# Convolution, windowed attention and top-2 expert layer over eight sequences

A Trainium2 kernel in raw Bass, and a series of changes to it. Each change is traced through the code, then its result is given.

Each batch passes through a strided convolution with normalisation, grouped-query attention with a tanh soft cap and a window, and a router that picks two of eight experts per token. The batches run as software-pipelined turns: in turn `b` the engines attend batch `b`, prepare batch `b + 1` and finish batch `b - 1`, all by hand-placed semaphores whose counts are computed from the batch index. PE cycles three PSUM banks for its general jobs (`filled`, `drained`), ScalarE and VectorE split results into high and low parts, and Pool does elementwise work, divides by the softmax sums and scatters rows by indirect DMA into `xs`. After the last batch, sync finishes padding `xs` (`pad_done`), waits for every scatter, and loads 128-row tiles for the expert matmuls. Pool scatters the gated results into `ys`, from which the output is formed.

## The inputs

The reference program's inputs, by name, type and shape:

~~~text
x: float32 [8, 750, 256]
L0_tok_conv_w: float32 [256, 256, 2]
L0_tok_conv_b: float32 [256]
L0_tok_ln_gamma: float32 [256]
L0_tok_ln_beta: float32 [256]
L0_attn_Wq: float32 [1024, 256]
L0_attn_Wk: float32 [256, 256]
L0_attn_Wv: float32 [256, 256]
L0_attn_Wo: float32 [256, 1024]
L0_ffn_wg1: float32 [256, 64]
L0_ffn_bg1: float32 [64]
L0_ffn_wg2: float32 [64, 8]
L0_ffn_w_in: float32 [8, 256, 512]
L0_ffn_w_out: float32 [8, 512, 256]
~~~

## The kernel

This version passes the check below. Parts that the changes do not touch are left out, as marked.

~~~python
import concourse.bass as bass
from concourse import mybir
from contextlib import ExitStack
F32 = mybir.dt.float32
F32R = mybir.dt.float32r
I32 = mybir.dt.int32
U32 = mybir.dt.uint32
ALU = mybir.AluOpType
ACT = mybir.ActivationFunctionType
AX = mybir.AxisListType
BATCHES, FRAMES, DM = 8, 750, 256
SEQ = FRAMES // 2
P = 128
TT = -(-SEQ // P)
LAST = SEQ - (TT - 1) * P
QW = SEQ + SEQ % 2
TOK = BATCHES * SEQ
HEADS, KV, HD = 16, 4, 64
PAIRS = HEADS // 2
WINDOW = 256
SOFTCAP = 30.0
SCALE = HD ** -0.5
EPS = 1e-5
EXPERTS, HID, TOPK, GATE = 8, 512, 2, 64
CAP = TOK + P
ROW = DM + 2
FT = (TOK * TOPK + EXPERTS * (P - 1)) // P
NOWHERE = EXPERTS * CAP
OFF = 1 << 20
UNROLL = 6
HALVES = (slice(0, HID // 2), slice(HID // 2, HID))
EARLY_EXPERTS = 4
assert FT % UNROLL == 0 and TT == 3 and SEQ <= WINDOW + P
W0, W1, W2 = QW, QW - P, QW - 2 * P
REG = W0 + W2
assert REG == 2 * W1 and REG <= 512
LAG = 2
NP_ = 4
NR = 4
SR = 8
SW = QW // SR
assert QW % SR == 0
QKV = [f"q{j}" for j in range(PAIRS)] + ["k0", "k1", "v0", "v1", "v2"]
WO = ["w0", "w1", "w2"]
XT = ["xt0", "xt1", "xt2"]
CV = ["cv0", "cv1", "cv2"]
X2T = ["x2t0", "x2t1"]
XNT = ["xnt0", "xnt1"]
RK = ["tri", "tot"]
def jobs_of(back, front, attention=True):
    out = list(QKV) if attention else []
    out += WO if back else []
    out += XT + CV if front else []
    out += X2T + ["g", "l"] if back else []
    out += RK if back else []
    out += XNT if front else []
    return out
PER_TURN = len(jobs_of(True, True))
assert PER_TURN % 3 == 0
PROLOGUE = XT + CV + XNT
FIRST_JOB = PER_TURN - len(PROLOGUE) - len(jobs_of(False, True))
class Turn:
    def __init__(self, b):
        self.b = b
        self.attention = not (isinstance(b, int) and b in (-1, BATCHES))
        self.back = not (isinstance(b, int) and b <= 0)
        self.front = not (isinstance(b, int) and b >= BATCHES - 1)
        if isinstance(b, int) and b == -1:
            names, self.base = PROLOGUE, FIRST_JOB
        elif isinstance(b, int) and b == 0:
            names, self.base = jobs_of(False, True), FIRST_JOB + len(PROLOGUE)
        elif isinstance(b, int) and b == BATCHES:
            names, self.base = jobs_of(True, False, False), PER_TURN * (BATCHES - 1) + len(jobs_of(True, False))
        else:
            names, self.base = jobs_of(True, self.front), b * PER_TURN
        start = 0 if not isinstance(self.base, int) else self.base % 3
        self.local = {name: k for k, name in enumerate(names)}
        self.bank_start = start
    def bank(self, name):
        return (self.bank_start + self.local[name]) % 3
    def before(self, name):
        return self.base + (self.local[name] - FIRST_JOB)
    def upto(self, name):
        return self.base + (self.local[name] - FIRST_JOB + 1)
def turns(engine_loop, body):
    body(Turn(0))
    body(Turn(1))
    with engine_loop(2, BATCHES - 1) as b:
        body(Turn(b))
    body(Turn(BATCHES - 1))
def front_done(b):
    return Turn(b).base - FIRST_JOB
def recip_uses(n, p):
    per_batch = PAIRS // NR
    if isinstance(n, int):
        return n // PAIRS * per_batch + p // NR + 1
    return (n - p) // NR + (p // NR + 1)
def sent(b):
    return b * (16 * TOPK * TT)
class Link:
    def __init__(self, sem, engine):
        self.sem, self.engine, self.n = sem, engine, 0
    def __call__(self, instruction):
        instruction.then_inc(self.sem, 1)
        self.n = self.n + 1
        self.engine.wait_ge(self.sem, self.n)
def build(nc, x, conv_w, conv_b, gamma, beta, wq, wk, wv, wo, wg1, bg1, wg2, w_in, w_out, xs, ys, rs_dram, out):
    ctx = ExitStack()
    with ctx:
        def sem(name):
            return ctx.enter_context(nc.semaphore(name))
        def sb(stack, name, shape, dt=F32):
            return stack.enter_context(nc.sbuf_tensor(name, shape, dt))
# ... lines 114 to 233 left out
        ps = ctx.enter_context(nc.psum_tensor("ps", [P, 8, 512], F32))
        S_BANK, O_BANK, G_BANK = 0, 3, 5
# ... lines 236 to 297 left out
        block = ctx.enter_context(nc.Block())
        def general(turn, name, width=512):
            return ps[:, G_BANK + turn.bank(name), 0:width]
        def h_tile(b, t):
            return h_all[:, bass.ds((b * TT + t) * DM, DM)]
        def h_batch(b):
            return h_all[:, bass.ds(b * (TT * DM), TT * DM)].rearrange("p (t d) -> p t d", t=TT)
        stage = prob[:, :, :].rearrange("p n c -> p (n c)")
        ST_CONV, ST_Q = 0, 4 * DM
        ST_KV = ST_Q + 2 * HEADS * HD
        @block.sync
        def _(sp):
            def load_x(b):
                sp.dma_start(x_sb[:, 0:TT - 1, :],
                             x[bass.ds(b, 1), 0:(TT - 1) * P, :].rearrange("a (t p) f -> p (a t) f", p=P)
                             ).then_inc(x_in, 16)
                sp.dma_start(x_sb[0:LAST, TT - 1, :],
                             x[bass.ds(b, 1), (TT - 1) * P:SEQ, :].rearrange("a p f -> p (a f)")).then_inc(x_in, 16)
            sp.wait_ge(consts, 1)
            load_x(0)
            sp.dma_start(stage[:, ST_CONV:ST_Q].rearrange("p (c o) -> p c o", c=4),
# ... lines 319 to 325 left out
            sp.dma_start(wo_sb[:, :, :], wo.rearrange("(c p) o -> p c o", p=P)).then_inc(weights_in[2], 16)
            sp.dma_start(wg1_sb[:, :, :], wg1.rearrange("(c p) o -> p c o", p=P)).then_inc(weights_in[2], 16)
            sp.dma_start(wg2_sb[:, :], wg2).then_inc(weights_in[2], 16)
            sp.dma_start(bg1_sb[:, :], bg1.rearrange("(g a) -> g a", a=1)).then_inc(weights_in[2], 16)
            def next_x(b):
                sp.wait_ge(drained, Turn(b - 2).upto(XT[-1]))
                sp.wait_ge(x_summed, b)
                load_x(b)
            next_x(1)
            sp.wait_ge(consts, 3)
            sp.dma_start(xs[NOWHERE:NOWHERE + P, :], pad_rows[:, :]).then_inc(pad_done, 16)
            def spread_sums(n, slot):
                sp.wait_ge(raised[0], n + 1)
                sp.dma_start(sums[0:SR, slot, :], ring[64:65, slot, 0, :]).then_inc(sums_in[slot], 16)
                sp.wait_ge(raised[1], n + 1)
                sp.dma_start(sums[SR:2 * SR, slot, :], ring[0:1, slot, 1, :]).then_inc(sums_in[slot], 16)
            def spread_recip(n, slot, uses):
                sp.wait_ge(rsums_ready, n + 1)
                sp.dma_start(rs_dram[slot, :, :].rearrange("s (r c) -> (s r) c", r=SR),
                             rsums[:, slot, :]).then_inc(rsums_out, 16)
                sp.wait_ge(rsums_out, (n + 1) * 16)
                for half in range(2):
                    sp.dma_start(recip[64 * half:64 * half + 64, slot, :],
                                 rs_dram[slot, half, :].partition_broadcast(64)).then_inc(recip_in[slot], 16)
            def turn_loads(b, load):
                for p in range(PAIRS):
                    n = b * PAIRS + p
                    spread_sums(n, p % NR)
                    spread_recip(n, p % NR, None)
                    if p == 1 and load:
                        load()
            turn_loads(0, lambda: next_x(2))
            with sp.Fori(3, BATCHES) as loaded:
                turn_loads(loaded - 2, lambda: next_x(loaded))
            turn_loads(BATCHES - 2, None)
            turn_loads(BATCHES - 1, None)
            last = Turn(BATCHES)
            sp.wait_ge(filled, last.upto("w2"))
            sp.wait_ge(drained, last.upto("w2"))
            def load_expert(e):
                for half, w in enumerate((w_in, w_out)):
                    if e >= 2:
                        sp.wait_ge(exp_lo, 2 * (e - 2) + half + 1)
                    c = 2 if half == 0 else 4
                    sp.dma_start(raw[:, e % 2, half, :].rearrange("p (c o) -> p c o", c=c),
                                 w[e, :, :].rearrange("(c p) o -> p c o", p=P)).then_inc(raw_in[e % 2][half], 16)
            for e in range(EARLY_EXPERTS):
                load_expert(e)
            sp.wait_ge(pad_ready, 1)
            for e in range(EXPERTS):
                row = sp.value_load(padi[0:1, e:e + 1], min_val=0, max_val=NOWHERE - P)
                sp.dma_start(xs[bass.ds(row, P), :], pad_rows[:, :]).then_inc(pad_done, 16)
            sp.wait_ge(table_ready, 1)
            sp.wait_ge(pad_done, 16 * (EXPERTS + 1))
            sp.wait_ge(scattered, sent(BATCHES))
            def load_rows(j, u, reuse):
                row = sp.value_load(table[0:1, 1, bass.ds(j, 1)], min_val=0, max_val=NOWHERE)
                if reuse is not None:
                    sp.wait_ge(y_out[u % 3], reuse)
                sp.dma_start(xt_rows[:, u, :], xs[bass.ds(row, P), :]).then_inc(rows_in[u], 16)
            for u in range(UNROLL):
                load_rows(u, u, None)
            for e in range(EARLY_EXPERTS, EXPERTS):
                load_expert(e)
            with sp.Fori(1, FT // UNROLL) as i:
                for u in range(UNROLL):
                    load_rows(i * UNROLL + u, u, i * 32 - 16 + 16 * (u // 3))
# ... lines 393 to 397 left out
                             ys[b * SEQ:b * SEQ + (TT - 1) * P, :].rearrange("(t p) f -> p t f", p=P)
                             ).then_inc(fin_loaded[b], 16)
                sp.dma_start(fin_in[0:LAST, b, TT - 1, :],
                             ys[b * SEQ + (TT - 1) * P:(b + 1) * SEQ, :]).then_inc(fin_loaded[b], 16)
        @block.gpsimd
        def _(pool):
            g = nc.gpsimd
            link = Link(pool_link, pool)
            def tick(before):
                pool.wait_ge(ticked, before + 1)
                g.tensor_tensor(tick_pool[:, :], eps_c[0:1, 0:1], eps_c[0:1, 0:1], ALU.add).then_inc(ticked, 1)
            g.memset(x_sb[:, TT - 1, :], 0.0).then_inc(consts, 1)
            g.memset(tick_pool[:, :], 0.0).then_inc(ticked, 1)
            g.memset(eps_c[:, :], EPS)
            g.memset(minus_half[:, :], -0.5)
            link(g.memset(ident[:, :], 0.0))
            g.affine_select(out=ident[:, :], in_=ident[:, :], compare_op=ALU.not_equal, fill=1.0, base=0,
                            pattern=[[-1, P]], channel_multiplier=1).then_inc(consts, 1)
            def other_constants():
                g.memset(ones_m[:, :], 1.0)
                g.memset(before_m[:, :], 1.0)
                g.memset(causal[:, :], 1.0)
# ... lines 420 to 446 left out
                g.affine_select(out=beyond[:, TT - 1, :], in_=beyond[:, TT - 1, :], compare_op=ALU.is_ge,
                                fill=float(OFF), base=LAST - 1, pattern=[[0, TOPK]], channel_multiplier=-1
                                ).then_inc(consts, 1)
            def rstd(which, mv, ve, r, count):
                pool.wait_ge(var_ready[which], count)
                link(g.tensor_tensor(ve[:, :], mv[:, :, 1], eps_c[:, :], ALU.add))
                g.tensor_tensor(r[:, :], ve[:, :], minus_half[:, :], ALU.pow).then_inc(rstd_ready[which], 1)
            def front_sum(b):
                pool.wait_ge(x_in, 32 * (b + 1))
                if not isinstance(b, int) or b > 0:
                    pool.wait_ge(z_ready, b)
                g.tensor_tensor(xsum[:, :, :], x_sb[:, :, 0:DM], x_sb[:, :, DM:2 * DM], ALU.add
                                ).then_inc(x_summed, 1)
                pool.wait_ge(x_summed, b + 1)
                g.tensor_tensor(xsum[:, :, :], xsum[:, :, :],
                                bias2[:, :].unsqueeze(1).to_broadcast([P, TT, DM]),
                                ALU.add).then_inc(xsum_ready, 1)
            def front_affine(b):
                pool.wait_ge(z_ready, b + 1)
                link(g.tensor_tensor(xsum[:, :, :], y_sb[:, :, :],
                                     gamma_b[:, :].unsqueeze(1).to_broadcast([P, TT, DM]), ALU.mult))
                g.tensor_tensor(h_batch(b), xsum[:, :, :],
                                beta_b[:, :].unsqueeze(1).to_broadcast([P, TT, DM]),
                                ALU.add).then_inc(h1_ready, 1)
            def front(b):
                rstd(0, mv1, ve1, rstd1, b + 1)
                front_affine(b)
                rstd(1, mv2, ve2, rstd2, b + 1)
            def dispatch(b):
                pool.wait_ge(slots_ready, b + 1)
                pool.wait_ge(copy_ready, b + 1)
                tick(b)
                for t in range(TT):
                    for k in range(TOPK):
                        g.indirect_dma_start(
                            out=xs, out_offset=bass.IndirectOffsetOnAxis(ap=slot[:, t, k:k + 1], axis=0),
                            in_=payload[:, k, t, :], in_offset=None,
                            bounds_check=EXPERTS * CAP - 1, oob_is_err=False).then_inc(scattered, 16)
            def divide(n, p):
                slot = p % NR
                pool.wait_ge(recip_in[slot], recip_uses(n, p) * 32)
                for half in range(2):
                    rows = slice(64 * half, 64 * half + 64)
                    last = g.tensor_tensor(ot[rows, p, :], ring[rows, slot, half, :], recip[rows, slot, :], ALU.mult)
                last.then_inc(normed, 1)
            pool.wait_ge(consts_in, 48)
            link(g.tensor_tensor(bias2[:, :], bias2[:, :], bias2[:, :], ALU.add))
            front_sum(0)
            other_constants()
            front(0)
            def turn(tn):
                b = tn.b
                first = b * PAIRS
                if tn.front:
                    front_sum(b + 1)
                if tn.back:
                    rstd(2, mv3, ve3, rstd3, b)
                if tn.front:
                    rstd(0, mv1, ve1, rstd1, b + 2)
                    front_affine(b + 1)
                    pool.wait_ge(h1_ready, b + 2)
                else:
                    pool.wait_ge(rstd_ready[2], b)
                if not isinstance(b, int) or b > 1:
                    pool.wait_ge(scattered, sent(b - 1))
                divide(first, 0)
                if tn.front:
                    pool.wait_ge(normed, first + 1)
                    rstd(1, mv2, ve2, rstd2, b + 2)
                    pool.wait_ge(rstd_ready[1], b + 2)
                for p in range(1, PAIRS):
                    divide(first + p, p)
                pool.wait_ge(normed, first + PAIRS)
                if tn.back:
                    dispatch(b - 1)
            loop_links = 4
            turn(Turn(0))
            turn(Turn(1))
            base = link.n
            with pool.Fori(2, BATCHES - 1) as b:
                link.n = (b - 2) * loop_links + base
                turn(Turn(b))
            link.n = base + loop_links * (BATCHES - 3)
            turn(Turn(BATCHES - 1))
            rstd(2, mv3, ve3, rstd3, BATCHES)
            dispatch(BATCHES - 1)
            def scatter(j_done, u, fresh):
                pool.wait_ge(fy_done, j_done)
                tick(j_done + (BATCHES - 1))
                g.indirect_dma_start(
                    out=ys.rearrange("t (k d) -> (t k) d", k=TOPK),
                    out_offset=bass.IndirectOffsetOnAxis(ap=xt_rows[:, u, DM:DM + 1].bitcast(I32), axis=0),
                    in_=y_rows[:, u % 3, :], in_offset=None,
                    bounds_check=TOPK * TOK - 1, oob_is_err=False).then_inc(y_out[u % 3], 16)
            with pool.Fori(0, FT // UNROLL) as i:
                for u in range(UNROLL):
                    scatter(i * UNROLL + (u + 1), u, False)
        @block.scalar
        def _(act):
            s = nc.scalar
            F = ACT.Copy
            for src, dst in ((conv_b, bias2), (gamma, gamma_b), (beta, beta_b)):
                act.dma_start(dst[:, :], src.partition_broadcast(P)).then_inc(consts_in, 16)
            act.wait_ge(weights_in[0], 16)
            s.activation(cwh[:, :, :].rearrange("p c o -> p (c o)"), stage[:, ST_CONV:ST_Q], F
                         ).then_inc(split_hi, 1)
            def hi(tn, name, dst, width, src=None):
                act.wait_ge(filled, tn.upto(name))
                s.activation(dst, general(tn, name, width) if src is None else src, F).then_inc(hi_done, 1)
            def xt_hi(tn):
                for t in range(TT):
                    hi(tn, XT[t], xth[:, t, :], 512)
            def xnt_hi(tn):
                for c in range(2):
                    hi(tn, XNT[c], xnh[:, c, :], TT * P)
            xt_hi(Turn(-1))
            act.wait_ge(weights_in[1], 48)
            s.activation(wqh[:, :, :].rearrange("p c o -> p (c o)"), stage[:, ST_Q:ST_KV], F).then_inc(split_hi, 1)
            s.activation(wkvh[:, :, :, :].rearrange("p w c o -> p (w c o)"),
                         stage[:, ST_KV:ST_KV + 4 * KV * HD], F).then_inc(split_hi, 1)
            xnt_hi(Turn(-1))
            def raise_a(n, p):
                act.wait_ge(pv_done, 2 * n + 1)
                if not isinstance(n, int) or n >= NR:
                    act.wait_ge(normed, n - (NR - 1))
                s.activation(ring[:, p % NR, 0, :], ps[:, O_BANK, 0:QW], F).then_inc(raised[0], 1)
            def turn(tn):
                b = tn.b
                for j in range(PAIRS):
                    hi(tn, f"q{j}", qh[:, j, :], QW)
                    if j in (3, 7) and not (isinstance(b, int) and b == 0):
                        pair = PAIRS - LAG + (j == 7)
                        raise_a((b - 1) * PAIRS + pair, pair)
                for c in range(2):
                    act.wait_ge(filled, tn.upto(f"k{c}"))
                    if isinstance(b, int) and b == 0 and c == 0:
                        act.wait_ge(kv_clear, 1)
                    src = general(tn, f"k{c}", TT * P)
                    s.activation(kh[0:64, 2 * c, :], src[0:64, :], F)
                    s.activation(kh[64:128, 2 * c + 1, :], src[64:128, :], F).then_inc(hi_done, 1)
                for p in range(PAIRS):
                    n = b * PAIRS + p
                    if p == 0 and isinstance(b, int) and b == 0:
                        act.wait_ge(split_lo, 3)
                    act.wait_ge(scores, n + 1)
                    if not (isinstance(b, int) and b == 0 and p < NP_):
                        act.wait_ge(pv_done, 2 * n + (2 - 2 * NP_))
                    buf = prob[:, p % NP_, :]
                    s.activation(buf.rearrange("p (r c) -> p r c", r=3), ps[:, S_BANK:S_BANK + 3, 0:REG],
                                 ACT.Tanh, scale=SCALE / SOFTCAP).then_inc(capped, 1)
                    act.wait_ge(capped, n + 1)
                    s.activation(buf, buf, ACT.Exp, scale=SOFTCAP).then_inc(exped, 1)
                    if p >= LAG:
                        raise_a(n - LAG, p - LAG)
                    if p == 1 and tn.front:
                        xt_hi(tn)
                    if p == 3 and tn.back:
                        copy_rows(b - 1)
                    if p == 4 and tn.back:
                        gate(tn)
                    if p == 5 and tn.back:
                        router_exp(b - 1)
                    if p == 6 and tn.front:
                        xnt_hi(tn)
            def copy_rows(b):
                act.wait_ge(xn2_ready, b + 1)
                s.activation(payload[:, 1, :, 0:DM], payload[:, 0, :, 0:DM], F).then_inc(copy_ready, 1)
            def gate(tn):
                act.wait_ge(filled, tn.upto("g"))
                s.activation(gate_t[:, :], general(tn, "g", TT * P)[0:GATE, :], ACT.Gelu,
                             bias=bg1_sb[:, 0:1]).then_inc(gate_ready, 1)
            def router_exp(b):
                act.wait_ge(shift_ready, b + 1)
                s.activation(expd[:, :, :], shifted[:, :, :], ACT.Exp).then_inc(expd_ready, 1)
            turns(act.Fori, turn)
            def expert_hi(e):
                for half, dst in enumerate((wih, woh)):
                    act.wait_ge(raw_in[e % 2][half], 16 * (e // 2 + 1))
                    s.activation(dst[:, e * 1024:(e + 1) * 1024], raw[:, e % 2, half, :], F).then_inc(exp_hi, 1)
            last = Turn(BATCHES)
# ... lines 627 to 633 left out
            for e in range(2, EXPERTS):
                expert_hi(e)
            def fx_high(n, u):
                act.wait_ge(fx_filled, n + 1)
                s.activation(fxh[:, u % 2, :], ps[:, u % 2, 0:2 * P], F).then_inc(fx_hi, 1)
            def gelu(n, u):
                act.wait_ge(fh_filled, n + 1)
                s.activation(act_h[:, u % 2, :], ps[:, 2 + u % 2, :], ACT.Gelu).then_inc(gelued, 1)
            def ft_high(n, u):
                for half, cols in enumerate(HALVES):
                    act.wait_ge(ft_filled, n * 2 + (half + 1))
                    s.activation(fhh[:, u % 2, cols], ps[:, 4 + half, 0:HID // 2], F).then_inc(ft_hi, 1)
            def six(base, more):
                for u in range(UNROLL):
                    j = base + u
                    ft_high(j, u)
                    if more or u + 1 < UNROLL:
                        gelu(j + 1, u + 1)
                    if more or u + 2 < UNROLL:
                        fx_high(j + 2, u + 2)
            fx_high(0, 0)
            fx_high(1, 1)
            gelu(0, 0)
            with act.Fori(0, FT // UNROLL - 1) as i:
                six(i * UNROLL, True)
            six(FT - UNROLL, False)
            for b in range(BATCHES):
                act.wait_ge(fin_ready, b + 1)
                act.dma_start(out[b, 0:(TT - 1) * P, :].rearrange("(t p) f -> p t f", p=P),
                              fin_in[:, b, 0:TT - 1, 0:DM]).then_inc(fin_stored, 16)
                act.dma_start(out[b, (TT - 1) * P:SEQ, :], fin_in[0:LAST, b, TT - 1, 0:DM]
                              ).then_inc(fin_stored, 16)
            act.wait_ge(fin_stored, 32 * BATCHES)
        @block.vector
        def _(dve):
            v = nc.vector
            link = Link(dve_link, dve)
            def tick():
                return v.memset(tick_dve[:, :], 0.0)
            def split_low(dst_lo, src, hi_ap, count):
                dve.wait_ge(split_hi, count)
                v.tensor_tensor(dst_lo, src, hi_ap.bitcast(F32), ALU.subtract).then_inc(split_lo, 1)
            split_low(cwl[:, :, :].rearrange("p c o -> p (c o)"), stage[:, ST_CONV:ST_Q],
                      cwh[:, :, :].rearrange("p c o -> p (c o)"), 1)
            def lo(tn, name, dst, hi_ap, width, nth):
                dve.wait_ge(hi_done, nth)
                v.tensor_tensor(dst, general(tn, name, width), hi_ap.bitcast(F32),
                                ALU.subtract).then_inc(drained, 1)
            def hi_count(b, k):
                return b * 15 + (5 + k)
            def xt_lo(tn, first):
                for t in range(TT):
                    lo(tn, XT[t], xtl[:, t, :], xth[:, t, :], 512, first + t + 1)
            def xnt_lo(tn, first):
                for c in range(2):
                    lo(tn, XNT[c], xnl[:, c, :], xnh[:, c, :], TT * P, first + c + 1)
            def moments(src, mv, which, st):
                tick()
                for t in range(TT):
                    last = v.bn_stats(st[:, t, :], src(t))
                link(last)
                tick()
                for t in range(TT):
                    last = v.bn_aggr(mv[:, t, :], st[:, t, :])
                last.then_inc(var_ready[which], 1)
# ... lines 699 to 706 left out
            def norm(dst, src, mv, r, which, count, done):
                dve.wait_ge(rstd_ready[which], count)
                for t in range(TT):
                    last = v.tensor_scalar(dst(t), src(t), mv[:, t, 0:1], r[:, t:t + 1], ALU.subtract, ALU.mult)
                last.then_inc(done, 1)
            def front_norm(b):
                norm(lambda t: y_sb[:, t, :], lambda t: y_sb[:, t, :], mv1, rstd1, 0, b + 1, z_ready)
            def front_moments(b):
                dve.wait_ge(h1_ready, b + 1)
                moments(lambda t: h_tile(b, t), mv2, 1, stats)
            def front_xn(b):
                norm(lambda t: xn[:, t, :], lambda t: h_tile(b, t), mv2, rstd2, 1, b + 1, xn_ready)
            def residual(tn, b):
                for t in range(TT):
                    dve.wait_ge(filled, tn.upto(WO[t]))
                    v.tensor_tensor(h_tile(b, t), general(tn, WO[t], DM), h_tile(b, t), ALU.add
                                    ).then_inc(drained, 1)
                dve.wait_ge(drained, tn.upto(WO[TT - 1]))
                moments(lambda t: h_tile(b, t), mv3, 2, stats3)
            def back_xn(b):
                if not isinstance(b, int) or b > 0:
                    dve.wait_ge(scattered, sent(b))
                norm(lambda t: payload[:, 0, t, 0:DM], lambda t: h_tile(b, t), mv3, rstd3, 2, b + 1, xn2_ready)
            def x2t_copy(tn):
                for c in range(2):
                    dve.wait_ge(filled, tn.upto(X2T[c]))
                    v.tensor_copy(x2t[:, c, :], general(tn, X2T[c], TT * P)).then_inc(drained, 1)
            def shift(tn, b):
                dve.wait_ge(filled, tn.upto("l"))
                src = general(tn, "l", TT * EXPERTS).rearrange("p (t e) -> p t e", t=TT)
                link(v.tensor_reduce(mx[:, :, :], src, AX.X, ALU.max))
# ... lines 738 to 782 left out
            def raise_b(n, p):
                dve.wait_ge(pv_done, 2 * n + 2)
                if not isinstance(n, int) or n >= NR:
                    dve.wait_ge(normed, n - (NR - 1))
                v.tensor_copy(ring[:, p % NR, 1, :], ps[:, O_BANK + 1, 0:QW]).then_inc(raised[1], 1)
            def invert(n, p):
                slot_ = p % NR
                dve.wait_ge(sums_in[slot_], recip_uses(n, p) * 32)
                v.reciprocal(rsums[:, slot_, :], sums[:, slot_, :]).then_inc(rsums_ready, 1)
# ... lines 792 to 816 left out
            xnt_lo(first, 3)
            dve.wait_ge(consts, 3)
            dve.wait_ge(kv_clear, 1)
            def qkv_low(tn):
# ... lines 821 to 841 left out
                if not (isinstance(b, int) and b == 0):
                    invert((b - 1) * PAIRS + PAIRS - 1, PAIRS - 1)
            def turn(tn):
                b = tn.b
                qkv_low(tn)
                for p in range(PAIRS):
                    n = b * PAIRS + p
                    if p == 6 and tn.back:
                        choose(b - 1)
                    mask(n, p)
                    if p >= LAG:
                        raise_b(n - LAG, p - LAG)
                    if p == 1 and tn.back:
                        residual(tn, b - 1)
                    if p == 1 and tn.front:
                        xt_lo(tn, hi_count(b, PAIRS + 2))
                    if p == 2:
                        if tn.back:
                            back_xn(b - 1)
                        if tn.front:
                            conv_add(tn, b + 1)
                    if p == 3:
                        if tn.front:
                            front_norm(b + 1)
                        if tn.back:
                            x2t_copy(tn)
                    if p == 4 and tn.front:
                        front_moments(b + 1)
                    if p == 5:
                        if tn.front:
                            front_xn(b + 1)
                        if tn.back:
                            shift(tn, b - 1)
                    if p == 6:
                        if tn.back:
                            slots(tn, b - 1)
                        if tn.front:
                            xnt_lo(tn, hi_count(b, PAIRS + 5))
                    if p >= LAG:
                        invert(n - LAG, p - LAG)
            def expert_lo(e):
                for half, (dst, high) in enumerate(((wil, wih), (wol, woh))):
                    dve.wait_ge(exp_hi, 2 * e + half + 1)
                    v.tensor_tensor(dst[:, e * 1024:(e + 1) * 1024], raw[:, e % 2, half, :],
                                    high[:, e * 1024:(e + 1) * 1024].bitcast(F32), ALU.subtract
                                    ).then_inc(exp_lo, 1)
            turn(Turn(0))
            turn(Turn(1))
            start = link.n
            with dve.Fori(2, BATCHES - 1) as b:
                link.n = (b - 2) * LINKS + start
                turn(Turn(b))
            link.n = start + LINKS * (BATCHES - 3)
            before_last = link.n
            turn(Turn(BATCHES - 1))
            assert link.n - before_last == LINKS - 2, (link.n, before_last, LINKS)
            last_turn = Turn(BATCHES)
            last_pair = BATCHES * PAIRS - 1
            raise_b(last_pair - 1, PAIRS - 2)
            raise_b(last_pair, PAIRS - 1)
            invert(last_pair - 1, PAIRS - 2)
            invert(last_pair, PAIRS - 1)
# ... lines 904 to 932 left out
            v.tensor_copy(table[:, 0, :], expf[:, :])
            link(v.scalar_tensor_tensor(rowh[:, :], past[:, :], float(NOWHERE), rowg[:, :], ALU.mult, ALU.add))
            link(v.tensor_scalar(rowh[:, :], rowh[:, :], float(NOWHERE), None, ALU.min))
            v.tensor_copy(table[:, 1, :], rowh[:, :]).then_inc(table_ready, 1)
            for e in range(2, EXPERTS):
                expert_lo(e)
            def fx_low(n, u):
                dve.wait_ge(fx_hi, n + 1)
                v.tensor_tensor(fxl[:, u % 2, :], ps[:, u % 2, 0:2 * P], fxh[:, u % 2, :].bitcast(F32),
                                ALU.subtract).then_inc(fx_lo, 1)
            def ft_low(n, u):
                for half, cols in enumerate(HALVES):
                    dve.wait_ge(ft_hi, n * 2 + (half + 1))
                    v.tensor_tensor(fhl[:, u % 2, cols], ps[:, 4 + half, 0:HID // 2], fhh[:, u % 2, cols].bitcast(F32),
                                    ALU.subtract).then_inc(ft_lo, 1)
            def gated(n, u, reuse):
                if reuse is not None:
                    dve.wait_ge(y_out[u % 3], reuse)
                dve.wait_ge(fy_filled, n + 1)
                v.tensor_scalar(y_rows[:, u % 3, :], ps[:, 6 + u % 2, 0:DM], xt_rows[:, u % UNROLL, DM + 1:ROW],
                                None, ALU.mult).then_inc(fy_done, 1)
            def six(i, base, head, more):
                for u in range(UNROLL):
                    j = base + u
                    ft_low(j, u)
                    if more or u + 2 < UNROLL:
                        fx_low(j + 2, u + 2)
                    gated(j, u, None if head and u < 3 else i * 32 + (16 * (u // 3)))
# ... lines 961 to 974 left out
        def _(pe):
            t_ = nc.tensor
            def claim(tn, name):
                n = tn.before(name)
                if not isinstance(n, int):
                    pe.wait_ge(drained, n - 2)
                elif n >= 3:
                    pe.wait_ge(drained, n - 2)
            def three(out_ap, terms):
                steps = [(a, c) for ah, al, ch, cl in terms for a, c in ((ah, ch), (ah, cl), (al, ch))]
                for i, (a, c) in enumerate(steps):
                    last = t_.matmul(out_ap, a, c, start=(i == 0), stop=(i == len(steps) - 1))
                return last
            def transposes(tn):
                for t in range(TT):
                    claim(tn, XT[t])
                    dst = general(tn, XT[t])
                    for c in range(4):
                        last = t_.transpose(dst[:, c * P:(c + 1) * P], x_sb[:, t, c * P:(c + 1) * P], ident[:, :])
                    last.then_inc(filled, 1)
            def conv(tn, first):
                for t in range(TT):
                    claim(tn, CV[t])
# ... lines 998 to 1057 left out
            def output(tn, b):
                pe.wait_ge(normed, (b + 1) * PAIRS)
                for t in range(TT):
                    claim(tn, WO[t])
# ... lines 1062 to 1075 left out
            def router_hidden(tn, b):
                claim(tn, "g")
                pe.wait_ge(drained, tn.upto(X2T[1]))
                for c in range(2):
                    last = t_.matmul(general(tn, "g", TT * P)[0:GATE, :], wg1_sb[:, c, :], x2t[:, c, :],
                                     start=(c == 0), stop=(c == 1))
                last.then_inc(filled, 1)
            def router_logits(tn, b):
                claim(tn, "l")
                pe.wait_ge(gate_ready, b + 1)
                for t in range(TT):
                    last = t_.matmul(general(tn, "l")[:, t * EXPERTS:(t + 1) * EXPERTS],
                                     gate_t[:, t * P:(t + 1) * P], wg2_sb[:, :], start=True, stop=True)
                last.then_inc(filled, 1)
            def counts(tn, b):
                pe.wait_ge(chosen_ready, b + 1)
                for name, m in (("tri", before_m), ("tot", ones_m)):
                    claim(tn, name)
                    t_.matmul(general(tn, name, TT * EXPERTS), m[:, :],
                              chosen[:, :, :].rearrange("p t e -> p (t e)"), start=True, stop=True
                              ).then_inc(filled, 1)
            first = Turn(-1)
            pe.wait_ge(consts, 2)
            pe.wait_ge(x_in, 32)
            transposes(first)
# ... lines 1101 to 1103 left out
            pe.wait_ge(split_lo, 3)
            pe.wait_ge(consts, 3)
            def turn(tn):
                b = tn.b
                project(tn)
                for p in range(PAIRS):
                    n = b * PAIRS + p
                    if p == 0:
                        pe.wait_ge(drained, tn.upto("v2"))
                    score(n, p)
                    if p >= LAG:
                        values(n - LAG, p - LAG)
                    if p == 1 and tn.back:
                        pe.wait_ge(weights_in[2], 64)
                        output(tn, b - 1)
                    if p == 1 and tn.front:
                        pe.wait_ge(x_in, 32 * (b + 2))
                        transposes(tn)
                    if p == 2 and tn.front:
                        conv(tn, False)
                    if p == 3 and tn.back:
                        x2_transposes(tn, b - 1)
                    if p == 4 and tn.back:
                        router_hidden(tn, b - 1)
                    if p == 5 and tn.back:
                        router_logits(tn, b - 1)
                    if p == 6:
                        if tn.back:
                            counts(tn, b - 1)
                        if tn.front:
                            xn_transposes(tn, b + 1)
# ... lines 1135 to 1151 left out
            def up(n, u, e):
                pe.wait_ge(fx_lo, n + 1)
                if not isinstance(n, int) or n >= 2:
                    pe.wait_ge(gelued, n - 1)
                three(ps[:, 2 + u % 2, :],
                      [(fxh[:, u % 2, c * P:(c + 1) * P], fxl[:, u % 2, c * P:(c + 1) * P],
                        wih[:, bass.ds(e * 1024 + c * HID, HID)], wil[:, bass.ds(e * 1024 + c * HID, HID)])
                       for c in range(2)]).then_inc(fh_filled, 1)
            def h_transposes(n, u):
                pe.wait_ge(gelued, n + 1)
                for half in range(2):
                    if not isinstance(n, int) or n >= 1:
                        pe.wait_ge(ft_lo, n * 2 + (half - 1))
                    for c in (2 * half, 2 * half + 1):
                        last = t_.transpose(ps[:, 4 + half, c % 2 * P:(c % 2 + 1) * P],
                                            act_h[:, u % 2, c * P:(c + 1) * P], ident[:, :])
                    last.then_inc(ft_filled, 1)
            def down(n, u, e):
                if not isinstance(n, int) or n >= 2:
                    pe.wait_ge(fy_done, n - 1)
                dst = ps[:, 6 + u % 2, 0:DM]
                for half in range(2):
                    pe.wait_ge(ft_lo, n * 2 + (half + 1))
                    for c in (2 * half, 2 * half + 1):
                        cols = slice(c * P, (c + 1) * P)
                        at = bass.ds(e * 1024 + c * DM, DM)
                        t_.matmul(dst, fhh[:, u % 2, cols], woh[:, at], start=(c == 0), stop=False)
                        t_.matmul(dst, fhh[:, u % 2, cols], wol[:, at], start=False, stop=False)
                        last = t_.matmul(dst, fhl[:, u % 2, cols], woh[:, at], start=False, stop=(c == 3))
                last.then_inc(fy_filled, 1)
            def expert_of(j):
                e = pe.value_load(table[0:1, 0, bass.ds(j, 1)], min_val=0, max_val=EXPERTS - 1)
                pe.wait_ge(exp_lo, e * 2 + 2)
                return e
            def six(i, base, more):
                e = expert_of(base)
                for u in range(UNROLL):
                    j = base + u
                    h_transposes(j, u)
                    if more or u + 1 < UNROLL:
                        after = expert_of(j + 1)
                        up(j + 1, u + 1, after)
                    if more or u + 2 < UNROLL:
                        row_transposes(j + 2, u + 2, i if u + 2 < UNROLL else i + 1)
                    down(j, u, e)
                    e = after
# ... lines 1198 to 1205 left out
LINKS = 19
def kernel(x, L0_tok_conv_w, L0_tok_conv_b, L0_tok_ln_gamma, L0_tok_ln_beta, L0_attn_Wq, L0_attn_Wk, L0_attn_Wv,
# ... lines 1208 to 1211 left out
    def paired(w):
        w = np.asarray(w).reshape(2, 2, HEADS // KV, HD, -1)
        return w.transpose(0, 2, 1, 3, 4).reshape(HEADS * HD, -1)
# ... lines 1215 to 1232 left out
    args = [nc.dram_tensor(n, a.shape, mybir.dt.from_np(a.dtype), kind="ExternalInput").ap()
            for n, a in arrays.items()]
    xs = nc.dram_tensor("expert_rows", (NOWHERE + P, ROW), F32).ap()
    ys = nc.dram_tensor("gated_rows", (TOK, TOPK * DM), F32).ap()
    out = nc.dram_tensor("out", (BATCHES, SEQ, DM), F32, kind="ExternalOutput").ap()
    rs_dram = nc.dram_tensor("sum_reciprocals", (NR, 2, QW), F32).ap()
# ... lines 1239 to 1242 left out
~~~

## The check

Each version is built for the chip and then run in the instruction-level simulator with its race detector on. The run must end, and the outputs must be finite and agree with the reference within bounds. A version can fail by a data race (a PSUM bank conflict among them), a semaphore race, a deadlock, NaN or inf, wrong values, a read of memory that it has not written, or a refusal by the build. The simulator fills memory that was never written with NaN and refuses most reads of bytes that still belong to an earlier tile.

## Change 1, to the kernel above

~~~diff
--- before.py
+++ after.py
@@ -514,19 +514,21 @@
                     pool.wait_ge(normed, first + 1)
                     rstd(1, mv2, ve2, rstd2, b + 2)
                     pool.wait_ge(rstd_ready[1], b + 2)
-                for p in range(1, PAIRS):
+                for p in range(1, 5):
+                    divide(first + p, p)
+                if tn.back:
+                    pool.wait_ge(normed, first + 5)
+                    dispatch(b - 1)
+                for p in range(5, PAIRS):
                     divide(first + p, p)
                 pool.wait_ge(normed, first + PAIRS)
-                if tn.back:
-                    dispatch(b - 1)
             loop_links = 4
             turn(Turn(0))
-            turn(Turn(1))
             base = link.n
-            with pool.Fori(2, BATCHES - 1) as b:
-                link.n = (b - 2) * loop_links + base
+            with pool.Fori(1, BATCHES - 1) as b:
+                link.n = (b - 1) * loop_links + base
                 turn(Turn(b))
-            link.n = base + loop_links * (BATCHES - 3)
+            link.n = base + loop_links * (BATCHES - 2)
             turn(Turn(BATCHES - 1))
             rstd(2, mv3, ve3, rstd3, BATCHES)
             dispatch(BATCHES - 1)
~~~

The change moves `dispatch(b - 1)` on Pool between the fifth and sixth `divide` of a turn, behind a `normed` wait, and rolls Pool's `Turn(1)` into its loop. Two things are to be checked: whether `slots_ready` and `copy_ready` can arrive without the three later divides, and whether `link.n` and the `scattered` and `ticked` waits hold the right values when `b` is 1.

VectorE calls `slots(tn, b - 1)` at `p == 6`, ahead of that pass's `invert` of pair 4, whose reciprocal the fifth divide needs. Its `raise_b` there asks for `normed` at `first + 1`. ScalarE calls `copy_rows(b - 1)` at `p == 3`, where `raise_a` asks for `first - 2`. Neither signal needs divides 5 to 7.

At `b` equal to 1, `link.n` is `base`, the full turn makes four links, and six trips leave `base + loop_links * 6`. The `scattered` wait asks for 0, and `tick(0)` asks for the 1 that the memset gave. These counts hold.

What follows `dispatch` does not. Its six indirect DMAs read `slot` over 128 partitions and will raise `scattered` by 96. `divide(first + 5, 5)` waits only for `recip_in`, and its second half starts at partition 64, where other Q7 cores read than for a 128-partition instruction. The Trainium skill, page "GPSIMD Engine Reference", says consecutive Pool instructions are no barrier between cores. Two cores can read the same partitions at once: a data race.

Verdict: it fails with a data race.

Result: the version failed with a data race.

~~~text
RaceCondition: Serialization hazard (Pool instruction with Q7 core 4 reading SBUF partitions 64-79 then Pool instruction with Q7 core 0 reading SBUF partitions 64-79): the earlier instruction completes at semaphore $149 >= 96 and engine Pool has only waited for $149 >= 0 when the current instruction issues; two Q7 cores both reading, or both writing, the same 16 SBUF partitions at the same time can corrupt data and hang the Pool engine (seen on trn2 hardware). Make the Pool engine wait for the earlier instruction's completion before it issues the current one.
Earlier instruction:
[cut]
~~~

## Change 2, to the kernel above

~~~diff
--- before.py
+++ after.py
@@ -84,8 +84,7 @@
         return self.base + (self.local[name] - FIRST_JOB + 1)
 def turns(engine_loop, body):
     body(Turn(0))
-    body(Turn(1))
-    with engine_loop(2, BATCHES - 1) as b:
+    with engine_loop(1, BATCHES - 1) as b:
         body(Turn(b))
     body(Turn(BATCHES - 1))
 def front_done(b):
@@ -95,8 +94,6 @@
     if isinstance(n, int):
         return n // PAIRS * per_batch + p // NR + 1
     return (n - p) // NR + (p // NR + 1)
-def sent(b):
-    return b * (16 * TOPK * TT)
 class Link:
     def __init__(self, sem, engine):
         self.sem, self.engine, self.n = sem, engine, 0
@@ -332,8 +329,6 @@
                 sp.wait_ge(x_summed, b)
                 load_x(b)
             next_x(1)
-            sp.wait_ge(consts, 3)
-            sp.dma_start(xs[NOWHERE:NOWHERE + P, :], pad_rows[:, :]).then_inc(pad_done, 16)
             def spread_sums(n, slot):
                 sp.wait_ge(raised[0], n + 1)
                 sp.dma_start(sums[0:SR, slot, :], ring[64:65, slot, 0, :]).then_inc(sums_in[slot], 16)
@@ -355,8 +350,8 @@
                     if p == 1 and load:
                         load()
             turn_loads(0, lambda: next_x(2))
-            with sp.Fori(3, BATCHES) as loaded:
-                turn_loads(loaded - 2, lambda: next_x(loaded))
+            with sp.Fori(1, BATCHES - 2) as b:
+                turn_loads(b, lambda: next_x(b + 2))
             turn_loads(BATCHES - 2, None)
             turn_loads(BATCHES - 1, None)
             last = Turn(BATCHES)
@@ -371,13 +366,14 @@
                                  w[e, :, :].rearrange("(c p) o -> p c o", p=P)).then_inc(raw_in[e % 2][half], 16)
             for e in range(EARLY_EXPERTS):
                 load_expert(e)
+            sp.dma_start(xs[NOWHERE:NOWHERE + P, :], pad_rows[:, :]).then_inc(pad_done, 16)
             sp.wait_ge(pad_ready, 1)
             for e in range(EXPERTS):
                 row = sp.value_load(padi[0:1, e:e + 1], min_val=0, max_val=NOWHERE - P)
                 sp.dma_start(xs[bass.ds(row, P), :], pad_rows[:, :]).then_inc(pad_done, 16)
             sp.wait_ge(table_ready, 1)
             sp.wait_ge(pad_done, 16 * (EXPERTS + 1))
-            sp.wait_ge(scattered, sent(BATCHES))
+            sp.wait_ge(scattered, 16 * TOPK * TT * BATCHES)
             def load_rows(j, u, reuse):
                 row = sp.value_load(table[0:1, 1, bass.ds(j, 1)], min_val=0, max_val=NOWHERE)
                 if reuse is not None:
@@ -404,10 +400,10 @@
             g = nc.gpsimd
             link = Link(pool_link, pool)
             def tick(before):
-                pool.wait_ge(ticked, before + 1)
+                if not isinstance(before, int) or before > 0:
+                    pool.wait_ge(ticked, before)
                 g.tensor_tensor(tick_pool[:, :], eps_c[0:1, 0:1], eps_c[0:1, 0:1], ALU.add).then_inc(ticked, 1)
             g.memset(x_sb[:, TT - 1, :], 0.0).then_inc(consts, 1)
-            g.memset(tick_pool[:, :], 0.0).then_inc(ticked, 1)
             g.memset(eps_c[:, :], EPS)
             g.memset(minus_half[:, :], -0.5)
             link(g.memset(ident[:, :], 0.0))
@@ -508,7 +504,7 @@
                 else:
                     pool.wait_ge(rstd_ready[2], b)
                 if not isinstance(b, int) or b > 1:
-                    pool.wait_ge(scattered, sent(b - 1))
+                    pool.wait_ge(scattered, 16 * TOPK * TT * (b - 1))
                 divide(first, 0)
                 if tn.front:
                     pool.wait_ge(normed, first + 1)
@@ -521,12 +517,11 @@
                     dispatch(b - 1)
             loop_links = 4
             turn(Turn(0))
-            turn(Turn(1))
             base = link.n
-            with pool.Fori(2, BATCHES - 1) as b:
-                link.n = (b - 2) * loop_links + base
+            with pool.Fori(1, BATCHES - 1) as b:
+                link.n = (b - 1) * loop_links + base
                 turn(Turn(b))
-            link.n = base + loop_links * (BATCHES - 3)
+            link.n = base + loop_links * (BATCHES - 2)
             turn(Turn(BATCHES - 1))
             rstd(2, mv3, ve3, rstd3, BATCHES)
             dispatch(BATCHES - 1)
@@ -725,7 +720,7 @@
                 moments(lambda t: h_tile(b, t), mv3, 2, stats3)
             def back_xn(b):
                 if not isinstance(b, int) or b > 0:
-                    dve.wait_ge(scattered, sent(b))
+                    dve.wait_ge(scattered, 16 * TOPK * TT * b)
                 norm(lambda t: payload[:, 0, t, 0:DM], lambda t: h_tile(b, t), mv3, rstd3, 2, b + 1, xn2_ready)
             def x2t_copy(tn):
                 for c in range(2):
@@ -886,12 +881,11 @@
                                     high[:, e * 1024:(e + 1) * 1024].bitcast(F32), ALU.subtract
                                     ).then_inc(exp_lo, 1)
             turn(Turn(0))
-            turn(Turn(1))
             start = link.n
-            with dve.Fori(2, BATCHES - 1) as b:
-                link.n = (b - 2) * LINKS + start
+            with dve.Fori(1, BATCHES - 1) as b:
+                link.n = (b - 1) * LINKS + start
                 turn(Turn(b))
-            link.n = start + LINKS * (BATCHES - 3)
+            link.n = start + LINKS * (BATCHES - 2)
             before_last = link.n
             turn(Turn(BATCHES - 1))
             assert link.n - before_last == LINKS - 2, (link.n, before_last, LINKS)
~~~

The change rolls `Turn(1)` into the engine loops, reindexes sync's loop, inlines `sent`, drops the `tick_pool` memset, and moves the `xs[NOWHERE:NOWHERE + P, :]` pad write after the early `load_expert` calls. Two things are to be checked: whether every link count and wait in the loops is right at `b` equal to 1, and whether `pad_rows` is ordered before its DMA without the `consts` wait.

A symbolic `Turn(b)` has `back` and `front` true and base `b * PER_TURN`. `PER_TURN` is 30, so at 1 it gives base 30 and bank start 0, as integer `Turn(1)` does. A full turn makes four links on Pool and `LINKS`, 19, on VectorE. Both loops start from the count after `Turn(0)`, run six trips and leave with `BATCHES - 2` times the links of a full turn added to it. At 1 the `scattered` waits ask for 0. Sync's trips 1 to 5 load batches 3 to 7. Each `tick` has exactly `before` ticks ahead of it, so dropping the memset matches dropping the `+ 1`.

The pad DMA needs `consts` at 3. PE executes `pe.wait_ge(consts, 3)` before its first turn, when `filled` can hold only the eight prologue jobs. Sync reaches the moved DMA after `sp.wait_ge(filled, last.upto("w2"))`, which is 234, so `consts` had reached 3. Nine pad DMAs still give 144, and `dispatch`'s `bounds_check` keeps its scatters below `NOWHERE`.

Verdict: it passes the check.

Result: the version passed the check.

## Change 3, on top of change 2

~~~diff
--- before.py
+++ after.py
@@ -350,8 +350,8 @@
                     if p == 1 and load:
                         load()
             turn_loads(0, lambda: next_x(2))
-            with sp.Fori(1, BATCHES - 2) as b:
-                turn_loads(b, lambda: next_x(b + 2))
+            with sp.Fori(3, BATCHES) as loaded:
+                turn_loads(loaded - 2, lambda: next_x(loaded))
             turn_loads(BATCHES - 2, None)
             turn_loads(BATCHES - 1, None)
             last = Turn(BATCHES)
@@ -400,10 +400,10 @@
             g = nc.gpsimd
             link = Link(pool_link, pool)
             def tick(before):
-                if not isinstance(before, int) or before > 0:
-                    pool.wait_ge(ticked, before)
+                pool.wait_ge(ticked, before + 1)
                 g.tensor_tensor(tick_pool[:, :], eps_c[0:1, 0:1], eps_c[0:1, 0:1], ALU.add).then_inc(ticked, 1)
             g.memset(x_sb[:, TT - 1, :], 0.0).then_inc(consts, 1)
+            g.memset(tick_pool[:, :], 0.0).then_inc(ticked, 1)
             g.memset(eps_c[:, :], EPS)
             g.memset(minus_half[:, :], -0.5)
             link(g.memset(ident[:, :], 0.0))
~~~

The change reindexes sync's load loop from `b` to `loaded`, and restores the `tick_pool` memset that increments `ticked`, with `tick` waiting for `before + 1`. Two things are to be checked: whether the `before` passed by `dispatch` and `scatter` equals the ticks already issued, apart from the memset, and whether `turn_loads(loaded - 2, ...)` and `next_x(loaded)` visit the same batches with the same waits.

The restored memset raises `ticked` to 1 before any `tick`. `dispatch(b - 1)` runs once in each of turns 1 to 7, and `dispatch(BATCHES - 1)` follows, so the calls pass 0 to 7 in order, each equal to the ticks already issued. `scatter` passes `j_done + (BATCHES - 1)`; its first call has `j_done` 1 and passes 8, after eight dispatch ticks, and each later call adds one. With the memset counted, `before + 1` is exactly the number of increments issued earlier, so every wait can be met.

`sp.Fori(3, BATCHES)` visits 3 to 7, so `turn_loads` gets batches 1 to 5 and `next_x` gets 3 to 7, the five pairs of the version it starts from. Inside `next_x`, `Turn(b - 2)` is again turn 1 to 5, and `upto(XT[-1])` is 30 times that turn plus 18. `x_summed` is awaited at the batch to load, meaning all earlier batches are summed. The `n` in `spread_sums` and `spread_recip` keeps the same values, 8 to 47.

Verdict: it passes the check.

Result: the version passed the check.

## Change 4, on top of change 3

~~~diff
--- before.py
+++ after.py
@@ -400,10 +400,10 @@
             g = nc.gpsimd
             link = Link(pool_link, pool)
             def tick(before):
-                pool.wait_ge(ticked, before + 1)
+                if not isinstance(before, int) or before > 0:
+                    pool.wait_ge(ticked, before)
                 g.tensor_tensor(tick_pool[:, :], eps_c[0:1, 0:1], eps_c[0:1, 0:1], ALU.add).then_inc(ticked, 1)
             g.memset(x_sb[:, TT - 1, :], 0.0).then_inc(consts, 1)
-            g.memset(tick_pool[:, :], 0.0).then_inc(ticked, 1)
             g.memset(eps_c[:, :], EPS)
             g.memset(minus_half[:, :], -0.5)
             link(g.memset(ident[:, :], 0.0))
@@ -517,11 +517,12 @@
                     dispatch(b - 1)
             loop_links = 4
             turn(Turn(0))
+            turn(Turn(1))
             base = link.n
-            with pool.Fori(1, BATCHES - 1) as b:
-                link.n = (b - 1) * loop_links + base
+            with pool.Fori(2, BATCHES - 1) as b:
+                link.n = (b - 2) * loop_links + base
                 turn(Turn(b))
-            link.n = base + loop_links * (BATCHES - 2)
+            link.n = base + loop_links * (BATCHES - 3)
             turn(Turn(BATCHES - 1))
             rstd(2, mv3, ve3, rstd3, BATCHES)
             dispatch(BATCHES - 1)
~~~

The change removes the `tick_pool` memset, lowers the `ticked` wait by one, and unrolls `Turn(1)` on Pool alone, so that its loop starts at 2. Two things are to be checked: whether `ticked` equals the number of earlier ticks at every `dispatch` and `scatter`, and whether `link.n` matches the `pool_link` increments on entering the loop, in each iteration and after it.

Pool calls `dispatch(0)` in the integer `Turn(1)`, so `tick(0)` takes no wait, and no tick stands before it. The loop's trips 2 to 6 dispatch batches 1 to 5 and wait for `ticked` at 1 to 5. `Turn(BATCHES - 1)` dispatches 6, and the last call dispatches 7. That is eight ticks, and `scatter` starts with `1 + (BATCHES - 1)`, which is 8, rising by one per call. Each wait equals the ticks issued before it, with no memset counted.

`Turn(1)` has `front` and `back` true, so it makes four links: `rstd(2)`, `rstd(0)`, `front_affine` and `rstd(1)`. `base` is read after it. At `b` equal to 2, `link.n` is `base`; each trip adds `loop_links`, 4; the five trips leave `base + loop_links * (BATCHES - 3)`, which is `base + 20`. Integer 1 skips the `scattered` wait, which asked for 0 at that turn. `recip_uses` gives `2 + p // NR + 1` from either of its branches, so the divides wait as in the version it starts from.

Verdict: it passes the check.

Result: the version passed the check.

## Change 5, on top of change 3

~~~diff
--- before.py
+++ after.py
@@ -84,7 +84,8 @@
         return self.base + (self.local[name] - FIRST_JOB + 1)
 def turns(engine_loop, body):
     body(Turn(0))
-    with engine_loop(1, BATCHES - 1) as b:
+    body(Turn(1))
+    with engine_loop(2, BATCHES - 1) as b:
         body(Turn(b))
     body(Turn(BATCHES - 1))
 def front_done(b):
@@ -400,10 +401,10 @@
             g = nc.gpsimd
             link = Link(pool_link, pool)
             def tick(before):
-                pool.wait_ge(ticked, before + 1)
+                if not isinstance(before, int) or before > 0:
+                    pool.wait_ge(ticked, before)
                 g.tensor_tensor(tick_pool[:, :], eps_c[0:1, 0:1], eps_c[0:1, 0:1], ALU.add).then_inc(ticked, 1)
             g.memset(x_sb[:, TT - 1, :], 0.0).then_inc(consts, 1)
-            g.memset(tick_pool[:, :], 0.0).then_inc(ticked, 1)
             g.memset(eps_c[:, :], EPS)
             g.memset(minus_half[:, :], -0.5)
             link(g.memset(ident[:, :], 0.0))
~~~

The change unrolls `Turn(1)` in the shared `turns` helper, leaves the separate Pool and DVE loops starting at 1, and removes the `tick_pool` memset with its `ticked` count. Two things are to be checked: whether engines using `turns` emit the same waits, increments and banks for batch 1 as the rolled loops expect, and whether each `tick` waits for exactly the ticks before it.

`turns(act.Fori, turn)` now traces an integer `Turn(1)`. Its base is 30 and 30 % 3 is 0, so banks start at 0 as for a symbolic `b`, and `front` and `back` are true, so the job list is the same. In ScalarE's turn the integer tests only single out batch 0 or `n` below `NR`. Here `raise_a` starts at pair 6 and waits for `normed` at `n - (NR - 1)`, 3, and the `pv_done` wait for `prob` starts at 10, the symbolic values. On PE, `claim` skips its wait only below 3, and this turn's first `before` is 29. Batch 1 therefore gives the same counts that the Pool and VectorE loops, still starting at 1, expect.

Pool's loop trips 1 to 6 pass `before` 0 to 5, then 6 in `Turn(BATCHES - 1)` and 7 after it. The symbolic first trip waits for `ticked` at 0, which holds at once. `scatter` starts at `1 + (BATCHES - 1)`, 8, with eight ticks issued, and rises by one per call, so each wait equals the earlier ticks.

Verdict: it passes the check.

Result: the version passed the check.

## Change 6, on top of change 2

~~~diff
--- before.py
+++ after.py
@@ -350,8 +350,8 @@
                     if p == 1 and load:
                         load()
             turn_loads(0, lambda: next_x(2))
-            with sp.Fori(1, BATCHES - 2) as b:
-                turn_loads(b, lambda: next_x(b + 2))
+            with sp.Fori(3, BATCHES) as loaded:
+                turn_loads(loaded - 2, lambda: next_x(loaded))
             turn_loads(BATCHES - 2, None)
             turn_loads(BATCHES - 1, None)
             last = Turn(BATCHES)
@@ -366,7 +366,6 @@
                                  w[e, :, :].rearrange("(c p) o -> p c o", p=P)).then_inc(raw_in[e % 2][half], 16)
             for e in range(EARLY_EXPERTS):
                 load_expert(e)
-            sp.dma_start(xs[NOWHERE:NOWHERE + P, :], pad_rows[:, :]).then_inc(pad_done, 16)
             sp.wait_ge(pad_ready, 1)
             for e in range(EXPERTS):
                 row = sp.value_load(padi[0:1, e:e + 1], min_val=0, max_val=NOWHERE - P)
~~~

The change reindexes sync's load loop from `b` to `loaded`, and deletes the DMA of `pad_rows` into `xs[NOWHERE:NOWHERE + P, :]`. Two things are to be checked: whether the remaining DMAs can raise `pad_done` to the `16 * (EXPERTS + 1)` that sync waits for, and whether every `xs` row that `load_rows` can read, up to a start of `NOWHERE`, has been written.

`pad_done` is raised by sync's pad DMAs alone: the deleted one and the eight in `for e in range(EXPERTS)`. Eight times 16 is 128, and `sp.wait_ge(pad_done, 16 * (EXPERTS + 1))` asks for 144. Sync itself stands at that wait, and no later instruction of another engine raises the count, so it never passes.

Behind it lie `load_rows` and `load_expert` for experts 4 to 7. ScalarE's `expert_hi(4)` asks for `raw_in[0][0]` at 48 and has 32, from experts 0 and 2. VectorE's `expert_lo(4)` then asks for `exp_hi` at 9 and has 8. With no rows loaded nothing reaches `gated`, so Pool's first `scatter` waits for `fy_done` at 1 forever. The reindexed loop still visits batches 1 to 5 and is not involved.

The second place is a fault as well. `load_rows` may start at `NOWHERE`, while the expert pads and `dispatch`'s scatters stay below it, so those 128 rows would be unwritten. No such read is ever issued, because the wait stops sync first: a deadlock.

Verdict: it deadlocks.

Result: the version deadlocked.

~~~text
DeadlockException: Deadlock detected!
simulate(): machine quiescent with 37 timeline(s) still parked — deadlock:
  core 0 I-1116: parked on SemWait { wait: SyncWait { sync_type: semaphore, id: 177, ant_name: Some("fy_done"), wait_mode: sem_ge_reg, wait_value: None, wait_reg: Some("Pool_tmp_1112") }, receive_overhead_ns: 8 }
  core 0 I-1628: parked on SemWait { wait: SyncWait { sync_type: semaphore, id: 156, ant_name: Some("raw_in00"), wait_mode: sem_ge_imm, wait_value: Some(48), wait_reg: None }, receive_overhead_ns: 8 }
  core 0 I-1630: parked on DeviceAcquire { device: Engine { engine: Activation, component: WAIT_STAGE }, role: OTHER, parts: DeviceParts { mask: 65535, mode: 0 } }
  core 0 I-1632: parked on DeviceAcquire { device: Engine { engine: Activation, component: WAIT_STAGE }, role: OTHER, parts: DeviceParts { mask: 65535, mode: 0 } }
[cut]
~~~
